# A change to a kernel

A Trainium2 kernel in raw Bass. Each change is traced through the code before it is run; then its result is given, and at the end why.

## The inputs

From the reference program:

~~~python
kernel_name = 'mk_decoder_postln_d1_seqx_r4_ecc4c3'
~~~

The reference program's inputs, by name, type and shape:

~~~text
x: float32 [32, 256, 256]
ctx_1024: float32 [32, 120, 256]
fside_1xSxS2_0: float32 [1, 256, 120]
L0_attn_Wq: float32 [256, 256]
L0_attn_Wk: float32 [16, 256]
L0_attn_Wv: float32 [16, 256]
L0_xattn_W1: float32 [256, 256]
L0_xattn_b1: float32 [256]
L0_xattn_W2: float32 [256, 256]
L0_xattn_b2: float32 [256]
L0_ffn_Wg: float32 [8, 256]
L0_ffn_W1: float32 [8, 1024, 256]
L0_ffn_b1: float32 [8, 1024]
L0_ffn_Wo: float32 [256, 512]
L0_ffn_bo: float32 [256]
~~~

## The kernel

This version passes the check below. Parts that the changes do not touch are left out, as marked.

~~~python
from contextlib import ExitStack
import numpy as np
import concourse.bass as bass
from concourse import mybir
F32 = mybir.dt.float32
BF16 = mybir.dt.bfloat16
F32R = mybir.dt.float32r
U32 = mybir.dt.uint32
ALU = mybir.AluOpType
ACT = mybir.ActivationFunctionType
AX = mybir.AxisListType
P = 128
# ... lines 13 to 15 left out
KROWS = 96
MROWS = 3
class Step:
    def __init__(self, j, r):
        self.j, self.r = j, r
    def back(self, k):
        return Step(self.j, self.r - k)
    @property
    def fixed(self):
# ... lines 25 to 37 left out
def attention(nc, ctx, io, dram):
    B, S, D = io["x"].shape
    SC = io["context"].shape[1]
    NH = 16
    DK = D // NH
    DC = D // P
    QC = S // P
    E = io["wg_t"].shape[1]
    UNITS = 16
    SELF_SCALE = DK ** -0.5
    CROSS_SCALE = D ** -0.5
    GROUP = 4 * SC
    NGROUP = B // 4
    STRIDE = dram["stride"]
    def sb(name, shape, dt=F32):
        return ctx.enter_context(nc.sbuf_tensor(name, shape, dt))
    def ps(name, shape, dt=F32):
# ... lines 55 to 60 stand in the diff
    neg_one = sb("neg_one", [P, QC])
    eps_c = sb("eps_c", [P, QC])
    one_c = sb("one_c", [P, 1])
    wq = sb("wq", [P, DC, D])
    wk = sb("wk", [P, DC, KROWS])
    wv = sb("wv", [P, DC, DK])
    wg = sb("wg", [P, DC, E])
# ... lines 68 to 99 stand in the diff
    xres = sb("xres", [P, 2, QC, D])
    y1 = sb("y1", [P, 2, QC, D])
# ... lines 102 to 137 left out
    before = sb("before", [P, P], BF16)
# ... lines 139 to 143 left out
    base = dram["base"]
    psS = ps("psS", [P, 2, 512])
    psT = ps("psT", [P, 2, 512])
    psO = ps("psO", [P, 2, 512])
# ... lines 148 to 154 stand in the diff
        "dispatched0", "dispatched1",
        "q_projected", "kv_projected", "max_scored", "m_transposed", "scored", "pv_done", "att_transposed",
        "x1_transposed", "cross_scored", "cprob_transposed", "cross_out", "x2_transposed", "gate_scored", "counted",
        "q1_cast", "kv_cast", "k_mid", "m_copied", "exp_done", "att_copied", "x1t_copied", "cross_exp",
# ... lines 159 to 164 left out
    sm = {n: sem(n) for n in names}
    def wait(eng, name, value):
        if isinstance(value, int) and value <= 0:
            return
        eng.wait_ge(sm[name], value)
# ... lines 170 to 172 left out
    def active(b):
        return not b.fixed or 0 <= b.n < B
    def clamp(b):
        return Step(0, B - 1) if b.fixed and b.n >= B else b
    def pipeline(eng, step):
        for r in range(8):
            step(Step(0, r))
        with eng.Fori(2, B // 4) as j:
            for r in range(4):
# ... lines 182 to 208 stand in the diff
                sp.dma_start(xt[:, b.s2], io["x_t"][bass.ds(b.n, 1)].rearrange("o (c p) s -> p (o c) s", p=P)
# ... lines 210 to 215 stand in the diff
                sp.dma_start(dram["sum"][0:B * S, :].rearrange("(b s) d -> b s d", s=S)[bass.ds(b.n, 1)].rearrange("o (c p) d -> p (o c) d", p=P), x2[:, b.s2, :, 0:D]
                             ).then_inc(sm[f"x2_stored{b.s2}"], 16)
            b = t.back(3)
            if active(b):
                wait(sp, "y1_ready", done(b.back(2)))
                sp.dma_start(xres[:, b.s2], io["x"][bass.ds(b.n, 1)].rearrange("o (c p) d -> p (o c) d", p=P)
# ... lines 222 to 228 left out
            if active(b):
                wait(sp, "m_copied", done(b))
                sp.dma_start(qstack[KROWS:KROWS + MROWS, b.s4], mrows[:, b.s2]).then_inc(sm[f"m_stacked{b.s2}"], 16)
            b = t
            if active(b):
                wait(sp, "q1_cast", done(b))
                wait(sp, "q_split", done(b, 2))
                sp.dma_start(dram["q"][b.s2].rearrange("t (c p) s -> p t c s", p=P), qpart[:, b.s2]
                             ).then_inc(sm["q_stored"], 16)
                wait(sp, "q_stored", done(b, 16))
                wait(sp, "scored", done(b.back(4), UNITS))
                for i, part in enumerate(QPART):
# ... lines 241 to 246 stand in the diff
    @block.gpsimd
    def _(pool):
# ... lines 249 to 271 left out
        pool.tensor_copy(ident_b[:, :], ident[:, :]).then_inc(sm["consts_made"], 1)
# ... lines 273 to 280 left out
        def step(t):
            b7, b6, b4 = t.back(7), t.back(6), t.back(4)
            if active(b6):
                wait(pool, "slots_ready", done(b7))
                rstd(b6, "var2_ready", mv2, vare2, nmean2, rstd2, shift2, "rstd2_ready")
            if active(b7):
                if not active(b6):
                    wait(pool, "slots_ready", done(b7))
                for c in range(QC):
                    for k in range(2):
                        pool.indirect_dma_start(
                            out=dram["lists"], out_offset=bass.IndirectOffsetOnAxis(
                                ap=slots[:, b7.s2, 2 * c + k:2 * c + k + 1], axis=0),
                            in_=x2[:, b7.s2, c, :], in_offset=None).then_inc(sm[f"dispatched{b7.s2}"], 16)
            b = t
            if active(b):
                wait(pool, "q_rest", done(b))
                wait(pool, "q_stored", done(b.back(2), 16))
                pool.tensor_tensor(qpart[:, b.s2, 1], qrest[:, b.s2], one_c[:, :].unsqueeze(2).to_broadcast([P, DC, S]),
                                   ALU.mult).then_inc(sm["q_split"], 1)
                wait(pool, "q_split", 2 * b.n + 1)
                pool.tensor_tensor(qpart[:, b.s2, 2], qrest[:, b.s2], qpart[:, b.s2, 1], ALU.subtract
                                   ).then_inc(sm["q_split"], 1)
            if active(b4):
                wait(pool, "att_normed", done(b4, 2))
                wait(pool, f"xres_loaded{b4.s2}", 16 * b4.half + 16)
                pool.tensor_tensor(y1[:, b4.s2], att[:, b4.s2], xres[:, b4.s2], ALU.add).then_inc(sm["y1_ready"], 1)
                rstd(b4, "var1_ready", mv1, vare1, nmean1, rstd1, shift1, "rstd1_ready")
        pipeline(pool, step)
        for s in range(2):
            pool.wait_ge(sm[f"dispatched{s}"], 2 * QC * 16 * (B // 2))
# ... lines 312 to 353 stand in the diff
        bank_b = {"q_projected": ("q_rest", 0, 1, 1), "x2_transposed": ("x2t_copied", 6, 1, 1),
                  "gate_scored": ("gate_link", 6, 7, 1), "kv_projected": ("k_rest", 0, 1, 1),
                  "cprob_transposed": ("cprobt_copied", 5, 1, 1), "counted": ("slot_link", 6, 3, 1)}
        def bank_read(bank, t, use):
            order = list(bank)
            i = order.index(use)
            for k in range(len(order)) if t.fixed else ((i - 1) % len(order),):
# ... lines 361 to 374 left out
        def pv(b, w):
            g, kc = w // 2, w % 2
            wait(pe, "exp_done", UNITS * b.n + 4 * w + 4)
            if kc == 0:
                wait(pe, "att_copied", 2 * b.n + g - 1)
            for i in range(4):
                last = mm(psO[32 * i:32 * i + 32, g, :], vaug[:, b.s4, kc, :], probs[:, (4 * w + i) % PT, :],
                          start=kc == 0, stop=kc == 1)
            last.then_inc(sm["pv_done"], 1)
# ... lines 384 to 389 stand in the diff
                    wait(pe, "x1_ready", done(b5))
                    bank_read(bank_a, t, "x1_transposed")
                    for c in range(QC):
                        for k in range(DC):
                            last = nc.tensor.transpose(psA[:, k * S + c * P:k * S + (c + 1) * P],
# ... lines 395 to 422 left out
                if u == 6 and active(b2):
                    wait(pe, "m_split", done(b2))
# ... lines 425 to 473 left out
                if active(b1):
                    if u == 0:
                        wait(pe, f"q_stacked{b1.s2}", 6 * 16 * (b1.half + 1))
                        wait(pe, "k_split", done(b1))
                    wait(pe, "max_reduced", UNITS * b1.n + u - 1)
# ... lines 479 to 484 left out
                if active(b3):
# ... lines 486 to 488 left out
                    wait(pe, "exp_done", UNITS * b3.n + u - 1)
                    heads = qstack[0:KROWS + MROWS, b3.s4, 8 * g + i:8 * g + i + 5:4, :]
                    mm(psT[:, u % 2, :], kstack[0:KROWS + MROWS, b3.s4, kc * P:(kc + 1) * P], heads,
# ... lines 492 to 516 stand in the diff
                last = nc.scalar.activation(x[:, b.s2, c, 0:D], y[:, b.s2, c, :], ACT.Identity,
                                            scale=rs[:, b.s2, c:c + 1], bias=shift[:, b.s2, c:c + 1])
            last.then_inc(sm[name], 1)
        def copy_att(b, g):
            wait(act, "pv_done", 4 * b.n + 2 * g + 2)
            wait(act, "att_transposed", 2 * b.n + g - 1)
            copy(att_t[:, g, :], psO[:, g, :]).then_inc(sm["att_copied"], 1)
# ... lines 524 to 529 stand in the diff
                    norm(x1, rstd1, shift1, y1, b5, "rstd1_ready", "x1_ready")
                if u == 2 and active(b4):
                    copy_att(b4, 1)
                if u == 2 and active(b5):
                    wait(act, "x1_transposed", done(b5))
                    wait(act, "cross_scored", done(b5.back(2)))
                    copy(x1t[:, b5.s2].rearrange("p c s -> p (c s)"), psA[:, :]).then_inc(sm["x1t_copied"], 1)
                if u == 3 and active(t):
                    wait(act, "q_projected", done(t))
                    wait(act, "q_stored", done(t.back(2), 16))
                    copy(qpart[:, t.s2, 0].rearrange("p c s -> p (c s)"), psB[:, :]).then_inc(sm["q1_cast"], 1)
# ... lines 541 to 545 left out
                if u == 6 and active(b6):
                    wait(act, "x2_transposed", done(b6))
                    wait(act, "gate_scored", done(b6.back(2)))
                    copy(x2t[:, b6.s2].rearrange("p c s -> p (c s)"), psB[:, :]).then_inc(sm["x2t_copied"], 1)
                if u == 7 and active(b2):
                    wait(act, "m_transposed", done(b2))
                    wait(act, f"m_stacked{b2.s2}", 16 * b2.half)
                    copy(mrows[:, b2.s2], psA[0:MROWS * NH * QC, 0:P // 2].bitcast(BF16)).then_inc(sm["m_copied"], 1)
# ... lines 554 to 562 left out
                if u == 10 and active(t):
                    wait(act, "kv_projected", done(t))
                    wait(act, "pv_done", 4 * (t.n - 3))
                    wait(act, "scored", UNITS * (t.n - 3))
                    copy(vaug[:, t.s4, :, 0:DK], psB[:, S:S + QC * DK].rearrange("p (c d) -> p c d", c=QC))
                    copy(kstack[0:KROWS, t.s4], psB[0:KROWS, 0:S]).then_inc(sm["kv_cast"], 1)
# ... lines 569 to 577 left out
                if u == 12 and active(t):
                    wait(act, "k_rest", done(t))
                    copy(kstack[32:64, t.s4], krest[32:64, t.s2])
                    copy(ksmall[64:80, t.s2], krest[64:80, t.s2]).then_inc(sm["k_mid"], 1)
                if u == 13 and active(b5):
                    wait(act, "cprob_transposed", done(b5))
                    wait(act, "cross_out", done(b5.back(2)))
                    copy(cprob_t[:, b5.s2], psB[0:SC, 0:S]).then_inc(sm["cprobt_copied"], 1)
                if active(b3):
                    wait(act, "scored", UNITS * b3.n + u + 1)
                    if u % 4 == 0:
                        wait(act, "pv_done", 4 * b3.n + u // 4 - 1)
                    nc.scalar.activation(probs[:, u % PT, :], psT[:, u % 2, :], ACT.Exp, scale=SELF_SCALE
# ... lines 591 to 610 stand in the diff
        def stats(y, out, b, name):
# ... lines 612 to 620 left out
        def att_reciprocal(b, g):
            view, rec = att_view(b, g)
            wait(dve, "att_transposed", 2 * b.n + g + 1)
            v.reciprocal(rec, view[:, :, :, DK]).then_inc(sm["den_ready"], 1)
# ... lines 625 to 631 left out
        def split_max(b, k):
            m, r, part = negmax[:, b.s2], mrest[:, b.s2], mpart[:, b.s2]
            if k == 0:
                wait(dve, "max_reduced", UNITS * (b.n + 1))
                wait(dve, "m_transposed", done(b.back(2)))
                v.tensor_copy(part[:, 0], m).then_inc(sm["m_link"], 1)
                return
            wait(dve, "m_link", 3 * b.n + k)
            if k == 1:
                v.tensor_tensor(r, m, part[:, 0], ALU.subtract).then_inc(sm["m_link"], 1)
            elif k == 2:
                v.tensor_copy(part[:, 1], r).then_inc(sm["m_link"], 1)
            else:
                v.tensor_tensor(part[:, 2], r, part[:, 1], ALU.subtract).then_inc(sm["m_split"], 1)
        def step(t):
# ... lines 647 to 652 stand in the diff
                    wait(dve, "gate_max", done(b6))
                if u == 13 and active(b4):
                    wait(dve, "stats1_ready", done(b4))
                if active(b1):
                    wait(dve, "max_scored", UNITS * b1.n + u + 1)
                    c, hp = u // 8, u % 8
                    v.tensor_reduce(negmax[:, b1.s2, 2 * hp:2 * hp + 2, c],
                                    psS[:, u % 2, :].rearrange("p (h k) -> p h k", h=2), AX.X, ALU.max, negate=True
# ... lines 661 to 671 left out
                if u == 1 and active(b7):
                    wait(dve, "slot_link", 3 * b7.n + 2)
                    v.tensor_reduce(slotf[:, b7.s2], chosen[:, b7.s2], AX.X, ALU.add).then_inc(sm["slot_link"], 1)
# ... lines 675 to 686 left out
                if u == 4 and active(b5):
                    wait(dve, "cross_scored", done(b5))
                    wait(dve, "cross_exp", done(b5.back(2)))
                    v.scalar_tensor_tensor(cscore[:, b5.s2], psA[:, 0:QC * SC].rearrange("p (c k) -> p c k", c=QC),
                                           CROSS_SCALE, mask[:, :, :], ALU.mult, ALU.add).then_inc(sm["score_link"], 1)
# ... lines 692 to 739 left out
                if u == 12 and active(b6):
                    wait(dve, "gate_exp", done(b6))
                    v.scalar_tensor_tensor(gden[:, b6.s2], gsum[:, b6.s2], GATE_EPS, gtop[:, b6.s2, :, 0], ALU.mult,
                                           ALU.add).then_inc(sm["gate_link"], 1)
# ... lines 744 to 759 left out
                if u == 14 and active(b5):
                    wait(dve, "crec_ready", done(b5))
                    wait(dve, "cross_out", done(b5))
                    for c in range(QC):
# ... lines 764 to 769 stand in the diff
                for c in range(QC):
# ... lines 771 to 773 left out
                if not b6.fixed or b6.n >= 2:
                    v.tensor_scalar(x2[:, b6.s2, :, D + E], x2[:, b6.s2, :, D + E], float(2 * S), None, ALU.add)
# ... lines 776 to 780 left out
                v.tensor_tensor(then, count[:, QC, :], now, ALU.add).then_inc(sm["slot_link"], 1)
        pipeline(dve, step)
def experts(nc, ctx, io, dram):
    base = dram["base"]
    T, D = dram["sum"].shape
    T -= P
    E, _, H2 = io["f1_t"].shape
    H = H2 // 2
    DC, HC = D // P, H // P
    ROW = D + E + 1
    STRIDE = dram["stride"]
    TILES = 2 * T // P + E
    def sb(name, shape, dt=F32):
        return ctx.enter_context(nc.sbuf_tensor(name, shape, dt))
# ... lines 795 to 807 stand in the diff
    upto = sb("upto", [P, E])
# ... lines 809 to 815 left out
    exp_tab = sb("exp_tab", [P, TILES], I32)
    pad_place = sb("pad_place", [P, E])
# ... lines 818 to 824 stand in the diff
    g = sb("g", [P, 2, H])
# ... lines 826 to 830 left out
    gt_hi = sb("gt_hi", [P, 2, HC * P], F32R)
    gt_lo = sb("gt_lo", [P, 2, HC * P], F32R)
# ... lines 833 to 835 left out
    psG = ps("psG", [P, 512])
# ... lines 837 to 843 stand in the diff
             "xet_rounded", "xet_split", "sig_ready", "gt_rounded", "gt_split",
             "hb_ready", "ha_ready", "g_ready", "yb_ready", "y_ready", "token_ready", "summed"]
    sm = {n: ctx.enter_context(nc.semaphore(n)) for n in names}
    def wait(eng, name, value):
        if isinstance(value, int) and value <= 0:
            return
        eng.wait_ge(sm[name], value)
    def done(i, per=1):
        return per * (i.n + 1)
    def active(i):
        return not i.fixed or 0 <= i.n < TILES
    def pipeline(eng, step):
        for r in range(8):
            step(Step(0, r))
        with eng.Fori(2, TILES // 4) as j:
            for r in range(4):
# ... lines 860 to 879 stand in the diff
        def step(t):
            if active(t):
                wait(sp, "y_ready", done(t.back(4)))
                row = sp.value_load(row_tab[0:1, bass.ds(t.n, 1)], min_val=0, max_val=E * STRIDE)
                sp.dma_start(xe[:, t.s4], dram["lists"][bass.ds(row, P), :]).then_inc(sm[f"xe_loaded{t.s4}"], 16)
        pipeline(sp, step)
    @block.gpsimd
    def _(pool):
        pool.memset(ident[:, :], 0.0)
        pool.memset(pad[:, :], 0.0).then_inc(sm["consts_made2"], 1)
# ... lines 890 to 893 left out
        pool.wait_ge(sm["consts_made2"], 1)
        pool.affine_select(out=ident[:, :], in_=ident[:, :], compare_op=ALU.not_equal, fill=1.0, base=0,
                           pattern=[[-1, P]], channel_multiplier=1)
        pool.iota(pad[:, ROW - 1:ROW], pattern=[[0, 1]], base=T, channel_multiplier=1,
                  allow_small_or_imprecise_dtypes=True).then_inc(sm["consts_made2"], 1)
        pool.wait_ge(sm["consts_made2"], 2)
        pool.dma_start(dram["lists"][E * STRIDE:E * STRIDE + P, :], pad[:, :]).then_inc(sm["pads_written"], 16)
        pool.dma_start(dram["sum"][T:T + P, :], pad[:, 0:D]).then_inc(sm["pads_written"], 16)
        pool.wait_ge(sm["pad_rows_ready"], 1)
# ... lines 903 to 908 stand in the diff
                wait(pool, "y_ready", done(o))
                wait(pool, "summed", 16 * o.n)
                wait(pool, "yb_ready", done(i))
                pool.tensor_tensor(y[:, i.s2], yb[:, i.s2], weight[:, i.s4].to_broadcast([P, D]), ALU.mult
                                   ).then_inc(sm["y_ready"], 1)
            if active(o):
                if o.fixed and not active(i):
                    wait(pool, "y_ready", done(o))
                    wait(pool, "summed", 16 * o.n)
                pool.indirect_dma_start(out=dram["sum"], out_offset=bass.IndirectOffsetOnAxis(
                    ap=token[:, o.s4:o.s4 + 1], axis=0), in_=y[:, o.s2], in_offset=None, compute_op=ALU.add
                    ).then_inc(sm["summed"], 16)
        pipeline(pool, step)
        pool.wait_ge(sm["summed"], 16 * TILES)
    @block.tensor
    def _(pe):
# ... lines 925 to 931 stand in the diff
                part = slice(k * P, (k + 1) * P)
                mm(out, hi[:, part], w_hi[:, k, columns], start=k == 0, stop=False)
                mm(out, hi[:, part], w_lo[:, k, columns], start=False, stop=False)
            lo_ready()
# ... lines 936 to 942 stand in the diff
                wait(pe, "xet_split", done(i.back(1)))
                for k in range(DC):
                    last = nc.tensor.transpose(psX[:, k * P:(k + 1) * P], xe[:, i.s4, k * P:(k + 1) * P], ident[:, :])
# ... lines 946 to 952 stand in the diff
                        lambda: wait(pe, "xet_split", done(i))).then_inc(sm["b_product"], 1)
            o = t.back(2)
            if active(o):
                wait(pe, "g_ready", done(o))
                wait(pe, "gt_split", done(o.back(1)))
                for k in range(HC):
                    last = nc.tensor.transpose(psG[:, k * P:(k + 1) * P], g[:, o.s2, k * P:(k + 1) * P], ident[:, :])
                last.then_inc(sm["g_transposed"], 1)
            if active(i):
# ... lines 962 to 967 stand in the diff
                product(psY[:, o.s2, 0:D], gt_hi[:, o.s2], gt_lo[:, o.s2], wo_hi, wo_lo, HC, slice(0, D),
                        lambda: wait(pe, "gt_split", done(o))).then_inc(sm["y_product"], 1)
        pipeline(pe, step)
    @block.scalar
    def _(act):
        copy = nc.scalar.copy
# ... lines 974 to 981 stand in the diff
                wait(act, "x_transposed", done(i))
                wait(act, "a_product", done(i.back(2)))
                copy(xet_hi[:, i.s2], psX[:, 0:D]).then_inc(sm["xet_rounded"], 1)
            o = t.back(2)
            if active(o):
                wait(act, "g_transposed", done(o))
                wait(act, "y_product", done(o.back(2)))
                copy(gt_hi[:, o.s2], psG[:, :]).then_inc(sm["gt_rounded"], 1)
            i = t.back(1)
            if active(i):
                wait(act, "hb_ready", done(i))
                wait(act, "g_ready", done(i.back(2)))
                nc.scalar.activation(sig[:, i.s2], hb[:, i.s2], ACT.Sigmoid).then_inc(sm["sig_ready"], 1)
        pipeline(act, step)
    @block.vector
    def _(dve):
        v = nc.vector
        links = 0
        def link(ins):
            nonlocal links
            links += 1
            ins.then_inc(sm["table_link"], 1)
            dve.wait_ge(sm["table_link"], links)
        dve.wait_ge(sm["consts_made2"], 2)
        last = base[:, 0, :]
        link(v.tensor_scalar(pad_place[:, :], last, partition[:, :], None, ALU.add))
        v.tensor_copy(pad_rows[:, :], pad_place[:, :]).then_inc(sm["pad_rows_ready"], 1)
# ... lines 1009 to 1018 left out
        for e in range(E):
            link(v.tensor_scalar(past[:, :], number[:, :], upto[:, e:e + 1], None, ALU.is_ge))
            link(v.scalar_tensor_tensor(rowf[:, :], past[:, :], skip[:, e:e + 1], rowf[:, :], ALU.mult, ALU.add))
            link(v.tensor_tensor(expf[:, :], expf[:, :], past[:, :], ALU.add))
        v.tensor_scalar(row_tab[:, :], rowf[:, :], float(E * STRIDE), None, ALU.min).then_inc(sm["tables_ready"], 1)
        v.tensor_scalar(exp_tab[:, :], expf[:, :], float(E - 1), None, ALU.min).then_inc(sm["tables_ready"], 1)
        dve.wait_ge(sm["tables_ready"], 2)
        dve.wait_ge(sm["wo_rounded"], 1)
# ... lines 1027 to 1039 stand in the diff
                wait(dve, "xet_rounded", done(x))
                v.tensor_tensor(xet_lo[:, x.s2], psX[:, 0:D], xet_hi[:, x.s2].bitcast(F32), ALU.subtract
                                ).then_inc(sm["xet_split"], 1)
            if active(i):
                e = dve.value_load(exp_tab[0:1, bass.ds(i.n, 1)], min_val=0, max_val=E - 1)
# ... lines 1045 to 1051 left out
                v.tensor_copy(weight[:, i.s4], xe[:, i.s4, bass.ds(e + D, 1)]).then_inc(sm["token_ready"], 1)
# ... lines 1053 to 1064 left out
            if active(o):
                wait(dve, "y_product", done(o))
                wait(dve, "y_ready", done(o.back(2)))
                v.tensor_tensor(yb[:, o.s2], psY[:, o.s2, 0:D], bo[:, :], ALU.add).then_inc(sm["yb_ready"], 1)
        pipeline(dve, step)
def final_norm(nc, ctx, io, dram):
    T, D = dram["sum"].shape
    T -= P
    QC = 4
    B = T // (P * QC)
    def sb(name, shape, dt=F32):
        return ctx.enter_context(nc.sbuf_tensor(name, shape, dt))
# ... lines 1077 to 1086 left out
    sm = {n: ctx.enter_context(nc.semaphore(n)) for n in names}
    def wait(eng, name, value):
        if isinstance(value, int) and value <= 0:
            return
        eng.wait_ge(sm[name], value)
    def active(b):
        return not b.fixed or 0 <= b.n < B
# ... lines 1094 to 1105 left out
    def _(sp):
        def step(t):
            if active(t):
                wait(sp, "normed", t.n - 3)
                sp.dma_start(total[:, t.s4], rows[bass.ds(t.n, 1)].rearrange("o p c d -> (o p) c d")
                             ).then_inc(sm[f"total_loaded{t.s4}"], 16)
        pipeline(sp, step)
    @block.scalar
    def _(act):
        def step(t):
            b = t.back(2)
            if active(b):
                wait(act, "normed", b.n + 1)
                act.dma_start(out[bass.ds(b.n, 1)].rearrange("o p c d -> (o p) c d"), result[:, b.s4]
                              ).then_inc(sm[f"result_stored{b.s4}"], 16)
        pipeline(act, step)
        for s in range(4):
            act.wait_ge(sm[f"result_stored{s}"], 16 * (B // 4))
    @block.gpsimd
    def _(pool):
# ... lines 1126 to 1128 left out
        def step(t):
            b = t.back(1)
            if active(b):
                wait(pool, "var3_ready", b.n + 1)
                pool.tensor_tensor(vare[:, b.s4], mv[:, b.s4, :, 1], eps_c[:, :], ALU.add).then_inc(sm["rstd3_ready"], 1)
                wait(pool, "rstd3_ready", 2 * b.n + 1)
                pool.tensor_tensor(rstd[:, b.s4], vare[:, b.s4], neg_half[:, :], ALU.pow).then_inc(sm["rstd3_ready"], 1)
        pipeline(pool, step)
    @block.vector
    def _(dve):
        v = nc.vector
        def step(t):
            if active(t):
                wait(dve, f"total_loaded{t.s4}", 16 * (t.j + t.r // 4) + 16)
                for c in range(QC):
                    last = v.bn_stats(stats[:, t.s4, c, :], total[:, t.s4, c, :])
                last.then_inc(sm["stats3_ready"], 1)
                wait(dve, "stats3_ready", t.n + 1)
            b = t.back(2)
            if active(b):
                wait(dve, "rstd3_ready", 2 * b.n + 2)
                wait(dve, f"result_stored{b.s4}", 16 * (b.j + b.r // 4))
                for c in range(QC):
                    last = v.tensor_scalar(result[:, b.s4, c, :], total[:, b.s4, c, :], mv[:, b.s4, c, 0:1],
                                           rstd[:, b.s4, c:c + 1], ALU.subtract, ALU.mult)
                last.then_inc(sm["normed"], 1)
            if active(t):
                for c in range(QC):
                    last = v.bn_aggr(mv[:, t.s4, c, :], stats[:, t.s4, c, :])
                last.then_inc(sm["var3_ready"], 1)
        pipeline(dve, step)
# ... lines 1160 to 1165 stand in the diff
        dram = {
            "q": nc.dram_tensor("q_parts", (2, 3, D, S), BF16, kind="Internal").ap(),
# ... lines 1168 to 1176 stand in the diff
def kernel(**inputs):
    from concourse import bacc
    from concourse.bass_utils import run_bass_kernel_spmd
    a = {k: np.asarray(v) for k, v in inputs.items()}
    D = a["x"].shape[2]
# ... lines 1182 to 1201 left out
    arrays, io = {}, {}
    for name, array in laid.items():
        array = np.ascontiguousarray(array)
        arrays[f"in_{name}"] = array
        io[name] = nc.dram_tensor(f"in_{name}", array.shape, mybir.dt.from_np(array.dtype), kind="ExternalInput").ap()
# ... lines 1207 to 1210 left out
~~~

## The check

Each version is built for the chip and then run in the instruction-level simulator with its race detector on. The run must end, and the outputs must be finite and agree with the reference within bounds. A version can fail by a data race, a semaphore race, a deadlock, NaN or inf, wrong values, a read of memory that it has not written, or a refusal by the build. The simulator fills memory that was never written with NaN and refuses most reads of bytes that still belong to an earlier tile.

## Change 1, to the kernel above

~~~diff
--- before.py
+++ after.py
@@ -55,6 +55,18 @@
         return ctx.enter_context(nc.psum_tensor(name, shape, dt))
     def sem(name):
         return ctx.enter_context(nc.semaphore(name))
+    qstack = sb("qstack", [P, 4, NH, S], BF16)
+    with (nc.sbuf_tensor("w1", [P, DC, D], F32) as w1, nc.sbuf_tensor("w2t", [P, DC, D], F32) as w2t,
+          nc.sbuf_tensor("wc", [P, DC, D], F32) as wc, nc.sbuf_tensor("gram", [P, DC, D], F32) as gram,
+          nc.sbuf_tensor("ctx_t", [P, DC, 2, GROUP], F32) as ctx_t):
+        pass
+    PT = 8
+    probs = sb("probs", [P, PT, 2 * S])
+    xt = sb("xt", [P, 2, DC, S])
+    qpart = sb("qpart", [P, 2, 3, DC, S], BF16)
+    qrest = sb("qrest", [P, 2, DC, S])
+    krest = sb("krest", [P, 2, S])
+    kstack = sb("kstack", [P, 4, S], BF16)
     ident = sb("ident", [P, P])
     ident_b = sb("ident_b", [P, P], BF16)
     neg_half = sb("neg_half", [P, QC])
@@ -68,32 +80,19 @@
     mask = sb("mask", [P, QC, SC])
     ones_row = sb("ones_row", [1, P])
     iota_e = sb("iota_e", [P, QC, E])
-    w1 = sb("w1", [P, DC, D])
-    w2t = sb("w2t", [P, DC, D])
     b1c = sb("b1c", [P, DC])
     b2c = sb("b2c", [P, DC])
-    wc = sb("wc", [P, DC, D])
     cvec = sb("cvec", [P, DC])
-    gram = sb("gram", [P, DC, D])
     uvec = sb("uvec", [P, DC])
     cc = sb("cc", [1, 1])
-    ctx_t = sb("ctx_t", [P, DC, 2, GROUP])
     keymap = sb("keymap", [P, DC, B * SC])
     keybias = sb("keybias", [1, B * SC])
-    xt = sb("xt", [P, 2, DC, S])
-    qpart = sb("qpart", [P, 2, 3, DC, S], BF16)
-    qrest = sb("qrest", [P, 2, DC, S])
-    krest = sb("krest", [P, 2, S])
     ksmall = sb("ksmall", [P, 2, S], BF16)
-    qstack = sb("qstack", [P, 4, NH, S], BF16)
-    kstack = sb("kstack", [P, 4, S], BF16)
     vaug = sb("vaug", [P, 4, QC, 32])
     negmax = sb("negmax", [P, 2, NH, QC])
     mrest = sb("mrest", [P, 2, NH, QC])
     mpart = sb("mpart", [P, 2, MROWS, NH, QC], BF16)
     mrows = sb("mrows", [MROWS * NH * QC, 2, P], BF16)
-    PT = 8
-    probs = sb("probs", [P, PT, 2 * S])
     att_t = sb("att_t", [P, 2, 2 * S])
     rden = sb("rden", [P, 2, QC * 8])
     att = sb("att", [P, 2, QC, D])
@@ -148,7 +147,7 @@
     psA = ps("psA", [P, 512])
     psB = ps("psB", [P, 512])
     names = [
-        "setup_loaded", "ctx_group_even", "ctx_group_odd", "consts_made", "wc_product", "c_product", "wc_copied", "gram_product",
+        "projections_loaded", "setup_loaded", "ctx_group_even", "ctx_group_odd", "consts_made", "wc_product", "c_product", "wc_copied", "gram_product",
         "gram_copied", "keymap_product", "keymap_copied",
         "xt_loaded0", "xt_loaded1", "xres_loaded0", "xres_loaded1", "ctxv_loaded0", "ctxv_loaded1",
         "q_stored", "q_stacked0", "q_stacked1", "m_stacked0", "m_stacked1", "x2_stored0", "x2_stored1",
@@ -182,27 +181,45 @@
                 step(Step(j, r))
         for r in range(7):
             step(Step(B // 4, r))
+    def load_context_group(eng, g):
+        name = "ctx_group_odd" if g % 2 else "ctx_group_even"
+        eng.dma_start(ctx_t[:, :, g % 2, :], io["context_t"][:, g * GROUP:(g + 1) * GROUP].rearrange("(c p) k -> p c k", p=P)
+                      ).then_inc(sm[name], 16)
+    def context_group(t, u):
+        places = [(0, UNITS)] * 2 + [(n, k) for n in (1, 2) for k in (3, 8, 13)]
+        return [g for g in range(NGROUP) if t.fixed and (t.n, u) == places[g]]
     block = ctx.enter_context(nc.Block())
     @block.sync
     def _(sp):
-        for dst, src in (
-            (wq, io["wq_t"].rearrange("(c p) o -> p c o", p=P)), (wv, io["wv_t"].rearrange("(c p) o -> p c o", p=P)),
-            (w1, io["w1"].rearrange("(c p) o -> p c o", p=P)), (w2t, io["w2_t"].rearrange("(c p) o -> p c o", p=P)),
-            (wg, io["wg_t"].rearrange("(c p) o -> p c o", p=P)), (mask, io["mask"].rearrange("(c p) k -> p c k", p=P)),
-        ):
-            sp.dma_start(dst[:, :, :], src).then_inc(sm["setup_loaded"], 16)
-        for dst, src in ((b1c, io["b1"]), (b2c, io["b2"])):
-            sp.dma_start(dst[:, :], src).then_inc(sm["setup_loaded"], 16)
+        for dst, src in ((wq, io["wq_t"].rearrange("(c p) o -> p c o", p=P)),
+                         (wv, io["wv_t"].rearrange("(c p) o -> p c o", p=P))):
+            sp.dma_start(dst[:, :, :], src).then_inc(sm["projections_loaded"], 16)
         for k in range(KROWS // DK):
             sp.dma_start(wk[:, :, k * DK:(k + 1) * DK],
-                         io["wk_t"].rearrange("(c p) o -> p c o", p=P)).then_inc(sm["setup_loaded"], 16)
-        for g in range(NGROUP):
-            if g >= 2:
-                sp.wait_ge(sm["keymap_product"], g - 1)
-            name = "ctx_group_odd" if g % 2 else "ctx_group_even"
-            sp.dma_start(ctx_t[:, :, g % 2, :],
-                         io["context_t"][:, g * GROUP:(g + 1) * GROUP].rearrange("(c p) k -> p c k", p=P)
-                         ).then_inc(sm[name], 16)
+                         io["wk_t"].rearrange("(c p) o -> p c o", p=P)).then_inc(sm["projections_loaded"], 16)
+        def load_setup():
+            for dst, src in (
+                (w1, io["w1"].rearrange("(c p) o -> p c o", p=P)), (w2t, io["w2_t"].rearrange("(c p) o -> p c o", p=P)),
+                (wg, io["wg_t"].rearrange("(c p) o -> p c o", p=P)), (mask, io["mask"].rearrange("(c p) k -> p c k", p=P)),
+            ):
+                sp.dma_start(dst[:, :, :], src).then_inc(sm["setup_loaded"], 16)
+            for dst, src in ((b1c, io["b1"]), (b2c, io["b2"])):
+                sp.dma_start(dst[:, :], src).then_inc(sm["setup_loaded"], 16)
+            for g in range(2):
+                load_context_group(sp, g)
+        def load_experts(t):
+            H2 = dram["b1"].shape[1] // E
+            if t.n == B + 1:
+                sp.dma_start(dram["bo"][:, :], io["bo"].unsqueeze(0).to_broadcast([P, D])).then_inc(dram["biases_loaded"], 16)
+                for e in range(E):
+                    sp.dma_start(dram["b1"][:, e * H2:(e + 1) * H2], io["f1_b"][e].unsqueeze(0).to_broadcast([P, H2])
+                                 ).then_inc(dram["biases_loaded"], 16)
+            if t.n == B + 3:
+                wait(sp, "pv_done", 4 * B)
+                wait(sp, "exp_done", UNITS * B)
+                for e in range(E):
+                    sp.dma_start(dram["w1_raw"][:, :, e * H2:(e + 1) * H2], io["f1_t"][e].rearrange("(c p) h -> p c h", p=P)
+                                 ).then_inc(dram["w1_loaded"][e], 16)
         def load_xt(b):
             if active(b):
                 wait(sp, "kv_projected", done(b.back(2)))
@@ -210,6 +227,8 @@
                              ).then_inc(sm[f"xt_loaded{b.s2}"], 16)
         def step(t):
             load_xt(t)
+            if t.fixed and t.n == 0:
+                load_setup()
             b = t.back(6)
             if active(b):
                 wait(sp, "x2_ready", done(b))
@@ -241,6 +260,8 @@
                     sp.dma_start(qstack[i * DK:(i + 1) * DK, b.s4],
                                  dram["q"][b.s2, part].rearrange("(h d) s -> d h s", d=DK)
                                  ).then_inc(sm[f"q_stacked{b.s2}"], 16)
+            if t.fixed:
+                load_experts(t)
         pipeline(sp, step)
         for s in range(2):
             sp.wait_ge(sm[f"x2_stored{s}"], 16 * (B // 2))
@@ -312,42 +333,44 @@
     @block.tensor
     def _(pe):
         mm = nc.tensor.matmul
-        pe.wait_ge(sm["setup_loaded"], 16 * (8 + KROWS // DK))
-        for oc in range(DC):
+        pe.wait_ge(sm["projections_loaded"], 16 * (2 + KROWS // DK))
+        pe.wait_ge(sm["consts_made"], 1)
+        def fold_projections():
+            pe.wait_ge(sm["setup_loaded"], 16 * 6)
+            for oc in range(DC):
+                for k in range(DC):
+                    last = mm(psO[:, oc, 0:D], w2t[:, k, oc * P:(oc + 1) * P], w1[:, k, :], start=k == 0,
+                              stop=k == DC - 1)
+            last.then_inc(sm["wc_product"], 1)
+            for oc in range(DC):
+                for k in range(DC):
+                    last = mm(psT[:, 0, oc:oc + 1], w2t[:, k, oc * P:(oc + 1) * P], b1c[:, k:k + 1], start=k == 0,
+                              stop=k == DC - 1)
+            last.then_inc(sm["c_product"], 1)
+            pe.wait_ge(sm["wc_copied"], 2)
+            for ic in range(DC):
+                for k in range(DC):
+                    mm(psO[:, ic, 0:D], wc[:, k, ic * P:(ic + 1) * P], wc[:, k, :], start=k == 0, stop=k == DC - 1)
+            for ic in range(DC):
+                for k in range(DC):
+                    mm(psT[:, 1, ic:ic + 1], wc[:, k, ic * P:(ic + 1) * P], cvec[:, k:k + 1], start=k == 0,
+                       stop=k == DC - 1)
             for k in range(DC):
-                last = mm(psS[:, oc, 0:D], w2t[:, k, oc * P:(oc + 1) * P], w1[:, k, :], start=k == 0, stop=k == DC - 1)
-        last.then_inc(sm["wc_product"], 1)
-        for oc in range(DC):
-            for k in range(DC):
-                last = mm(psT[:, 0, oc:oc + 1], w2t[:, k, oc * P:(oc + 1) * P], b1c[:, k:k + 1], start=k == 0,
-                          stop=k == DC - 1)
-        last.then_inc(sm["c_product"], 1)
-        pe.wait_ge(sm["wc_copied"], 2)
-        for ic in range(DC):
-            for k in range(DC):
-                mm(psS[:, ic, 0:D], wc[:, k, ic * P:(ic + 1) * P], wc[:, k, :], start=k == 0, stop=k == DC - 1)
-        for ic in range(DC):
-            for k in range(DC):
-                mm(psT[:, 1, ic:ic + 1], wc[:, k, ic * P:(ic + 1) * P], cvec[:, k:k + 1], start=k == 0,
-                   stop=k == DC - 1)
-        for k in range(DC):
-            last = mm(psO[0:1, 0, 0:1], cvec[:, k:k + 1], cvec[:, k:k + 1], start=k == 0, stop=k == DC - 1)
-        last.then_inc(sm["gram_product"], 1)
-        pe.wait_ge(sm["gram_copied"], 2)
-        for g in range(NGROUP):
+                last = mm(psA[0:1, 0:1], cvec[:, k:k + 1], cvec[:, k:k + 1], start=k == 0, stop=k == DC - 1)
+            last.then_inc(sm["gram_product"], 1)
+            pe.wait_ge(sm["gram_copied"], 2)
+        def map_contexts(g):
             pe.wait_ge(sm["ctx_group_odd" if g % 2 else "ctx_group_even"], 16 * (g // 2 + 1))
             if g >= 1:
                 pe.wait_ge(sm["keymap_copied"], 3 * g)
             for ic in range(DC):
                 for k in range(DC):
-                    mm(psS[:, ic, 0:GROUP], gram[:, k, ic * P:(ic + 1) * P], ctx_t[:, k, g % 2, :],
+                    mm(psO[:, ic, 0:GROUP], gram[:, k, ic * P:(ic + 1) * P], ctx_t[:, k, g % 2, :],
                        start=k == 0, stop=k == DC - 1)
             for k in range(DC):
                 last = mm(psT[0:1, 0, 0:GROUP], uvec[:, k:k + 1], ctx_t[:, k, g % 2, :], start=k == 0,
                           stop=k == DC - 1)
             last.then_inc(sm["keymap_product"], 1)
-        pe.wait_ge(sm["keymap_copied"], 3 * NGROUP)
-        pe.wait_ge(sm["consts_made"], 1)
         bank_a = {"x1_transposed": ("x1t_copied", 5, 1, 1), "cross_scored": ("score_link", 5, 1, 1),
                   "m_transposed": ("m_copied", 2, 1, 1), "att_transposed0": ("att_normed", 4, 2, 1),
                   "att_transposed1": ("att_normed", 4, 2, 2), "cross_out": ("y2_ready", 5, 1, 1)}
@@ -384,6 +407,8 @@
         def step(t):
             b1, b2, b3, b4, b5, b6 = (t.back(k) for k in range(1, 7))
             for u in range(UNITS):
+                for g in context_group(t, u):
+                    map_contexts(g)
                 if u == 1 and active(b4):
                     pv(b4, 3)
                 if u == 1 and active(b5):
@@ -492,25 +517,34 @@
                        start=True, stop=True).then_inc(sm["scored"], 1)
                     if u % 4 == 1 and u > 4:
                         pv(b3, u // 4 - 1)
+            if t.fixed and t.n == 0:
+                fold_projections()
+            for g in context_group(t, UNITS):
+                map_contexts(g)
+            if t.fixed and t.n == 3 - 1:
+                wait(pe, "keymap_copied", 3 * NGROUP)
         pipeline(pe, step)
     @block.scalar
     def _(act):
         copy = nc.scalar.copy
         act.wait_ge(sm["consts_made"], 1)
-        act.wait_ge(sm["wc_product"], 1)
-        for oc in range(DC):
-            last = copy(wc[:, oc, :], psS[:, oc, 0:D])
-        last.then_inc(sm["wc_copied"], 1)
-        act.wait_ge(sm["gram_product"], 1)
-        for ic in range(DC):
-            last = copy(gram[:, ic, :], psS[:, ic, 0:D])
-        last.then_inc(sm["gram_copied"], 1)
-        act.wait_ge(sm["gram_copied"], 2)
-        for g in range(NGROUP):
+        def copy_projections():
+            act.wait_ge(sm["wc_product"], 1)
+            for oc in range(DC):
+                last = copy(wc[:, oc, :], psO[:, oc, 0:D])
+            last.then_inc(sm["wc_copied"], 1)
+            act.wait_ge(sm["gram_product"], 1)
+            for ic in range(DC):
+                last = copy(gram[:, ic, :], psO[:, ic, 0:D])
+            last.then_inc(sm["gram_copied"], 1)
+            act.wait_ge(sm["gram_copied"], 2)
+        def copy_keymap(g):
             act.wait_ge(sm["keymap_product"], g + 1)
             for ic in range(DC):
-                nc.scalar.activation(keymap[:, ic, g * GROUP:(g + 1) * GROUP], psS[:, ic, 0:GROUP], ACT.Identity,
+                nc.scalar.activation(keymap[:, ic, g * GROUP:(g + 1) * GROUP], psO[:, ic, 0:GROUP], ACT.Identity,
                                      bias=uvec[:, ic:ic + 1]).then_inc(sm["keymap_copied"], 1)
+            if g + 2 < NGROUP:
+                load_context_group(act, g + 2)
         def norm(x, rs, shift, y, b, ready, name):
             wait(act, ready, done(b, 3))
             for c in range(QC):
@@ -524,6 +558,8 @@
         def step(t):
             b2, b3, b4, b5, b6 = (t.back(k) for k in range(2, 7))
             for u in range(UNITS):
+                for g in context_group(t, u):
+                    copy_keymap(g)
                 if u == 0 and active(b5):
                     wait(act, "y2_ready", done(b5.back(2)))
                     wait(act, "x1_transposed", done(b5.back(2)))
@@ -591,20 +627,25 @@
                                          ).then_inc(sm["exp_done"], 1)
                     if u == 11:
                         copy_att(b3, 0)
+            if t.fixed and t.n == 0:
+                copy_projections()
+            for g in context_group(t, UNITS):
+                copy_keymap(g)
         pipeline(act, step)
     @block.vector
     def _(dve):
         v = nc.vector
         v.memset(kstack[KROWS:KROWS + MROWS], 1.0)
         dve.wait_ge(sm["consts_made"], 1)
-        dve.wait_ge(sm["setup_loaded"], 16 * (8 + KROWS // DK))
-        dve.wait_ge(sm["c_product"], 1)
-        v.tensor_tensor(cvec[:, :], psT[:, 0, 0:DC], b2c[:, :], ALU.add).then_inc(sm["wc_copied"], 1)
-        dve.wait_ge(sm["gram_product"], 1)
-        v.tensor_copy(uvec[:, :], psT[:, 1, 0:DC])
-        v.tensor_copy(cc[:, :], psO[0:1, 0, 0:1]).then_inc(sm["gram_copied"], 1)
-        dve.wait_ge(sm["gram_copied"], 2)
-        for g in range(NGROUP):
+        def copy_vectors():
+            dve.wait_ge(sm["setup_loaded"], 16 * 6)
+            dve.wait_ge(sm["c_product"], 1)
+            v.tensor_tensor(cvec[:, :], psT[:, 0, 0:DC], b2c[:, :], ALU.add).then_inc(sm["wc_copied"], 1)
+            dve.wait_ge(sm["gram_product"], 1)
+            v.tensor_copy(uvec[:, :], psT[:, 1, 0:DC])
+            v.tensor_copy(cc[:, :], psA[0:1, 0:1]).then_inc(sm["gram_copied"], 1)
+            dve.wait_ge(sm["gram_copied"], 2)
+        def copy_keybias(g):
             dve.wait_ge(sm["keymap_product"], g + 1)
             v.tensor_scalar(keybias[:, g * GROUP:(g + 1) * GROUP], psT[0:1, 0, 0:GROUP], cc[:, :], None, ALU.add
                             ).then_inc(sm["keymap_copied"], 1)
@@ -647,6 +688,8 @@
             b1, b2, b4, b5, b6, b7 = (t.back(k) for k in (1, 2, 4, 5, 6, 7))
             gate = lambda k: dve.wait_ge(sm["gate_link"], done(b6, 7, k))
             for u in range(UNITS):
+                for g in context_group(t, u):
+                    copy_keybias(g)
                 if u == 1 and active(b6):
                     wait(dve, "stats2_ready", done(b6))
                 if u == 9 and active(b6):
@@ -764,6 +807,10 @@
                         last = v.scalar_tensor_tensor(y2[:, b5.s2, c, :], psA[:, c * D:(c + 1) * D],
                                                       crec[:, b5.s2, c:c + 1], x1[:, b5.s2, c, :], ALU.mult, ALU.add)
                     last.then_inc(sm["y2_ready"], 1)
+            if t.fixed and t.n == 0:
+                copy_vectors()
+            for g in context_group(t, UNITS):
+                copy_keybias(g)
             if active(b6):
                 gate(7)
                 wait(dve, "hot_ready", done(b6))
@@ -795,13 +842,12 @@
     def ps(name, shape, dt=F32):
         return ctx.enter_context(nc.psum_tensor(name, shape, dt))
     I32 = mybir.dt.int32
+    w1_lo = sb("w1_lo", [P, DC, E * H2], F32R)
     ident = sb("ident2", [P, P])
     w1_hi = sb("w1_hi", [P, DC, E * H2], F32R)
-    w1_lo = sb("w1_lo", [P, DC, E * H2], F32R)
-    b1 = sb("f_b1", [P, E * H2])
+    w1_raw, b1, bo = dram["w1_raw"], dram["b1"], dram["bo"]
     wo_hi = sb("wo_hi", [P, HC, D], F32R)
     wo_lo = sb("wo_lo", [P, HC, D], F32R)
-    bo = sb("f_bo", [P, D])
     cnt = sb("cnt", [P, E])
     cnti = sb("cnti", [P, E], I32)
     ntile = sb("ntile", [P, E])
@@ -818,7 +864,7 @@
     pad_rows = sb("pad_rows", [P, E], U32)
     pad = sb("pad", [P, ROW])
     partition = sb("partition", [P, 1])
-    with nc.sbuf_tensor("w1_raw", [P, 2, DC, H2], F32) as w1_raw, nc.sbuf_tensor("wo_raw", [P, HC, D], F32) as wo_raw:
+    with nc.sbuf_tensor("wo_raw", [P, HC, D], F32) as wo_raw:
         pass
     xe = sb("xe", [P, 4, ROW])
     hb = sb("hb", [P, 2, H])
@@ -837,7 +883,7 @@
     psHa = ps("psHa", [P, 2, 512])
     psHb = ps("psHb", [P, 2, 512])
     psY = ps("psY", [P, 2, 512])
-    names = ["weights_loaded", "wo_loaded", "w1_loaded0", "w1_loaded1", "consts_made2", "pads_made", "pads_written", "table_link", "tables_ready", "pad_rows_ready",
+    names = ["wo_loaded", "w1_split_pool", "consts_made2", "pads_made", "pads_written", "table_link", "tables_ready", "pad_rows_ready",
              "xe_loaded0", "xe_loaded1", "xe_loaded2", "xe_loaded3",
              "x_transposed", "b_product", "a_product", "g_transposed", "y_product",
              "w1_rounded", "w1_split", "wo_rounded", "wo_split",
@@ -860,20 +906,16 @@
                 step(Step(j, r))
         for r in range(4):
             step(Step(TILES // 4, r))
+    POOL_SPLITS = (1, 4, 6)
+    def split_w1(ops, eng, e, name):
+        part = slice(e * H2, (e + 1) * H2)
+        eng.wait_ge(sm["w1_rounded"], e + 1)
+        ops.tensor_tensor(w1_lo[:, :, part], w1_raw[:, :, part], w1_hi[:, :, part].bitcast(F32), ALU.subtract
+                          ).then_inc(sm[name], 1)
     block = ctx.enter_context(nc.Block())
     @block.sync
     def _(sp):
-        sp.dma_start(bo[:, :], io["bo"].unsqueeze(0).to_broadcast([P, D])).then_inc(sm["weights_loaded"], 16)
         sp.dma_start(wo_raw[:, :, :], io["wo_t"].rearrange("(c p) d -> p c d", p=P)).then_inc(sm["wo_loaded"], 16)
-        for e in range(E):
-            if e >= 2:
-                sp.wait_ge(sm["w1_split"], e - 1)
-            sp.dma_start(w1_raw[:, e % 2], io["f1_t"][e].rearrange("(c p) h -> p c h", p=P)
-                         ).then_inc(sm[f"w1_loaded{e % 2}"], 16)
-        for e in range(E):
-            sp.dma_start(b1[:, e * H2:(e + 1) * H2], io["f1_b"][e].unsqueeze(0).to_broadcast([P, H2])
-                         ).then_inc(sm["weights_loaded"], 16)
-        sp.wait_ge(sm["w1_split"], E)
         sp.wait_ge(sm["wo_split"], 1)
         sp.wait_ge(sm["tables_ready"], 2)
         sp.wait_ge(sm["pads_written"], 16 * (E + 2))
@@ -903,6 +945,8 @@
         for e in range(E):
             pool.indirect_dma_start(out=dram["lists"], out_offset=bass.IndirectOffsetOnAxis(
                 ap=pad_rows[:, e:e + 1], axis=0), in_=pad[:, :], in_offset=None).then_inc(sm["pads_written"], 16)
+        for e in POOL_SPLITS:
+            split_w1(pool, pool, e, "w1_split_pool")
         def step(t):
             i, o = t.back(2), t.back(3)
             if active(i):
@@ -925,7 +969,8 @@
         mm = nc.tensor.matmul
         pe.wait_ge(sm["consts_made2"], 2)
         pe.wait_ge(sm["tables_ready"], 2)
-        pe.wait_ge(sm["w1_split"], E)
+        pe.wait_ge(sm["w1_split"], E - len(POOL_SPLITS))
+        pe.wait_ge(sm["w1_split_pool"], len(POOL_SPLITS))
         pe.wait_ge(sm["wo_split"], 1)
         def product(out, hi, lo, w_hi, w_lo, chunks, columns, lo_ready):
             for k in range(chunks):
@@ -936,7 +981,13 @@
             for k in range(chunks):
                 last = mm(out, lo[:, k * P:(k + 1) * P], w_hi[:, k, columns], start=False, stop=k == chunks - 1)
             return last
-        def step(t):
+        def load_expert(i):
+            return pe.value_load(exp_tab[0:1, bass.ds(i.n, 1)], min_val=0, max_val=E - 1)
+        ahead = []
+        def step(t):
+            i = t.back(1)
+            if active(i):
+                e = ahead.pop() if ahead else load_expert(i)
             i = t
             if active(i):
                 wait(pe, f"xe_loaded{i.s4}", 16 * (i.j + i.r // 4) + 16)
@@ -946,7 +997,6 @@
                 last.then_inc(sm["x_transposed"], 1)
             i = t.back(1)
             if active(i):
-                e = pe.value_load(exp_tab[0:1, bass.ds(i.n, 1)], min_val=0, max_val=E - 1)
                 wait(pe, "xet_rounded", done(i))
                 wait(pe, "hb_ready", done(i.back(2)))
                 product(psHb[:, i.s2, :], xet_hi[:, i.s2], xet_lo[:, i.s2], w1_hi, w1_lo, DC, bass.ds(e * H2 + H, H),
@@ -962,6 +1012,8 @@
                 wait(pe, "ha_ready", done(i.back(2)))
                 product(psHa[:, i.s2, :], xet_hi[:, i.s2], xet_lo[:, i.s2], w1_hi, w1_lo, DC, bass.ds(e * H2, H),
                         lambda: None).then_inc(sm["a_product"], 1)
+            if active(i) and active(t) and t.r % 4 != 3:
+                ahead.append(load_expert(t))
             if active(o):
                 wait(pe, "gt_rounded", done(o))
                 wait(pe, "yb_ready", done(o.back(2)))
@@ -974,8 +1026,8 @@
         act.wait_ge(sm["wo_loaded"], 16)
         copy(wo_hi[:, :, :], wo_raw[:, :, :]).then_inc(sm["wo_rounded"], 1)
         for e in range(E):
-            act.wait_ge(sm[f"w1_loaded{e % 2}"], 16 * (e // 2 + 1))
-            copy(w1_hi[:, :, e * H2:(e + 1) * H2], w1_raw[:, e % 2]).then_inc(sm["w1_rounded"], 1)
+            act.wait_ge(dram["w1_loaded"][e], 16)
+            copy(w1_hi[:, :, e * H2:(e + 1) * H2], w1_raw[:, :, e * H2:(e + 1) * H2]).then_inc(sm["w1_rounded"], 1)
         def step(t):
             i = t
             if active(i):
@@ -1027,13 +1079,11 @@
         v.tensor_tensor(wo_lo[:, :, :], wo_raw[:, :, :], wo_hi[:, :, :].bitcast(F32), ALU.subtract
                         ).then_inc(sm["wo_split"], 1)
         for e in range(E):
-            block_e = slice(e * H2, (e + 1) * H2)
-            dve.wait_ge(sm["w1_rounded"], e + 1)
-            v.tensor_tensor(w1_lo[:, :, block_e], w1_raw[:, e % 2], w1_hi[:, :, block_e].bitcast(F32), ALU.subtract
-                            ).then_inc(sm["w1_split"], 1)
-        dve.wait_ge(sm["w1_split"], E)
+            if e not in POOL_SPLITS:
+                split_w1(v, dve, e, "w1_split")
+        dve.wait_ge(sm["w1_split"], E - len(POOL_SPLITS))
         dve.wait_ge(sm["wo_split"], 1)
-        dve.wait_ge(sm["weights_loaded"], 16 * (1 + E))
+        dve.wait_ge(dram["biases_loaded"], 16 * (1 + E))
         def step(t):
             x, i, o = t, t.back(1), t.back(2)
             if active(x):
@@ -1160,6 +1210,7 @@
 def decoder_layer(nc, io, out):
     B, S, D = io["x"].shape
     E = io["wg_t"].shape[1]
+    H2 = io["f1_b"].shape[1]
     T = B * S
     stride = T + P
     with ExitStack() as ctx:
@@ -1168,9 +1219,15 @@
             "sum": nc.dram_tensor("sums", (T + P, D), F32, kind="Internal").ap(),
             "lists": nc.dram_tensor("lists", (E * stride + P, D + E + 1), F32, kind="Internal").ap(),
             "base": ctx.enter_context(nc.sbuf_tensor("base", [P, 2, E], F32)),
+            "b1": ctx.enter_context(nc.sbuf_tensor("f_b1", [P, E * H2], F32)),
+            "bo": ctx.enter_context(nc.sbuf_tensor("f_bo", [P, D], F32)),
+            "biases_loaded": ctx.enter_context(nc.semaphore("biases_loaded")),
+            "w1_loaded": [ctx.enter_context(nc.semaphore(f"w1_loaded{e}")) for e in range(E)],
             "stride": stride,
             "out": out,
         }
+        with nc.sbuf_tensor("w1_raw", [P, D // P, E * H2], F32) as w1_raw:
+            dram["w1_raw"] = w1_raw
         for phase in (attention, experts, final_norm):
             with ExitStack() as own:
                 phase(nc, own, io, dram)
~~~

### Trace

1. Hunks in order.
 - Attention SBUF: `qstack` moves first; `w1`, `w2t`, `wc`, `gram`, `ctx_t` open and close; then `probs`, `xt`, `qpart`, `qrest`, `krest`, `kstack`.
 - Semaphores: `projections_loaded` added; `setup_loaded` shrinks to six DMAs.
 - SP: setup loads go into step 0, and expert biases and `w1_raw` load at t.n = B+1 and B+3.
 - PE, ACT, DVE: setup becomes functions run in steps 0 to 2, on `psO`, `psT` and `psA` instead of `psS`; ACT issues later context loads.
 - Experts: `w1_lo` moves first; `w1_raw`, `b1`, `bo` come from `dram`; Pool splits blocks 1, 4, 6; the PE loads the expert index ahead.
 - `decoder_layer`: new tensors and semaphores; `w1_raw` opened and closed before the phases.

2. Sizes. The printed slices give DK = 16 (six `wk` copies, factor 6 in `q_stacked`), so D = 256 and DC = 2. `psA` viewed as DC·S = 512 columns gives S = 256, QC = 2. `psG` holds HC·P, so H = 512, H2 = 1024. `places` has eight entries, so NGROUP can be at most 8; B = 32 is used below.

3. Which bytes does the setup group share? `w1`, `w2t`, `wc`, `gram` take 2048 bytes each, 8192. `ctx_t` takes 2·2·4·SC·4 = 64·SC. `cprob_t` comes from `psB[0:SC, ...]`, so SC ≤ 128 and `ctx_t` ≤ 8192. The group is at most 16384 bytes, and `probs` is 8·512·4 = 16384. So only `probs` covers it; `xt`, which SP fills at step 0, does not.

4. When is `probs` first written? By the Exp under `if active(b3)`, so at t.n = 3, after `wait(act, "scored", ...)`. The PE posts `scored` in step 3, after `wait(pe, "keymap_copied", 3 * NGROUP)` at the end of step 2. That count is two ACT increments and one DVE increment per group: 24 for 8 groups. All reads of `gram` and `ctx_t` and all context loads lie behind it, since every map first waited for its load. That orders the reuse.

5. Setup counts. `projections_loaded`: `wq`, `wv` and six `wk` make 8, matching `2 + KROWS // DK`. `setup_loaded`: `w1`, `w2t`, `wg`, `mask`, `b1c`, `b2c` make 6, and PE and DVE wait 16·6. PE reads `wg` and DVE reads `mask` in steps after those waits. Remaining readers in left-out lines cannot be checked.

6. PSUM of the setup at step 0. `fold_projections` runs after the unit loop of t.n = 0. `psO` is next used by `pv` and `psT` by scoring, both from t.n = 3. `psA` takes `cvec·cvec`; the bank_a uses start with `m_transposed` at b2, so t.n = 2. DVE copies `psA[0:1, 0:1]` before `gram_copied`, for which the PE waits to reach 2. `psO` is rewritten for the gram only after `wc_copied` 2. Group maps rewrite `psO` and `psT` bank 0 only after `keymap_copied` 3·g. No engine reads one of these banks while the PE writes it. The max scores of step 1 use `psS`, which the setup no longer touches.

7. Can context loads overwrite live data? SP loads g = 0, 1. ACT loads g+2 after `keymap_product` ≥ g+1, posted by the last matmul reading that slot. The Trainium skill states that matmuls complete in program order, so the slot is free. The PE waits 32 on `ctx_group_even` for g = 2; the second 16 is issued only after the first was consumed, so the two DMAs cannot mix their counts.

8. Do the interleaved maps deadlock? Step 0: PE maps 0, then for map 1 waits `keymap_copied` 3, supplied by ACT and DVE at the end of their own step 0. Step 1, u = 3: PE needs count 6 and the load ACT issued after group 0. DVE at u = 3 waits product 3, which the PE gives before its own unit-3 score; DVE's earlier waits need `max_scored` up to u = 2 only. At u = 8 PE needs 9, at u = 13 it needs 12, from ACT and DVE at u = 3 and 8. In step 2, ACT's u = 7 wait needs `m_transposed`, and ACT must pass it to copy g = 6 at u = 8, needed by PE at u = 13. The printed m block sits at `u == 6` on the PE, ahead of that. The final wait for 24 needs ACT and DVE at u = 13; ACT's u = 10 and u = 12 waits depend on kv work whose PE and DVE unit lines are left out, but nothing printed puts it after the end of step 2. No cycle appears.

9. Which bytes does `w1_raw` cover during attention? 2·8·1024·4 = 65536 from the start of the attention stack: `qstack` 32768, `probs` 16384, `xt` 4096, `qpart` 6144, `qrest` 4096, `krest` 2048. These sum to 65536; `kstack` lies just past it. All six must be dead at t.n = 35.

10. SP waits `pv_done` 4·B and `exp_done` 16·B. All `probs` reads are behind `pv_done`. `qstack` is read by scoring, behind `exp_done` through `scored`. `xt` is read by PE projections at t ≤ 31, earlier in PE order. `qpart` leaves by DMAs that SP waited for with `q_stored`. Pool reads of `qrest` end at `q_split`, waited by SP. `krest`: ACT's copies precede its last Exp in a strict FIFO; DVE's part ends at `k_split`, for which the PE waits. SP's own stacking DMAs are consumed through `q_stacked` waits on the PE; the `m_stacked` consumer is in lines left out. SP at step 35 blocks on work of PE and ACT at steps 34 and 35, for which SP has already issued the loads. So this neither races nor hangs on the printed lines.

11. Experts: what now lies over `w1_raw`? `w1_lo` is the first `sb` of that phase, at the same start, 65536 bytes, same layout. So `split_w1` works in place, element onto itself. ACT read block e before `w1_rounded` e+1, which each splitter waits for; ACT waited `w1_loaded[e]` 16. Different blocks are disjoint. Is a Pool subtract legal here? Both inputs and output are in SBUF, with no PSUM operand. VectorE fp32 `tensor_tensor` has no two-port mode, so in-place halves do not collide.

12. Counts and removed waits. Vector splits 5 blocks, Pool 3; PE waits 5 and 3. SP drops `w1_split`, but its `xe` loads overlay only `wo_raw`, and `wo_split` stays in front of them. Biases: one `bo` and eight `b1` DMAs, 16·9, waited by DVE, in tensors that live through all phases. The ACT loop waits for loads only, so Pool's split loop ends.

13. PE index prefetch: r = 1 loads index 0 and pushes 1; r = 2 pops it; r = 3 pops 2 and pushes nothing; r = 4 loads 3. The loop body begins and ends with `ahead` empty, and TILES = 136 divides by 4. In the tail `active(t)` is false, so nothing is left over. `e` is always for `t.back(1)`.

14. Space: `b1` and `bo` add about 33 KiB in attention, the overlay returns 12 to 16 KiB; the printed tensors stay well under the 208 KiB usable.

15. Nothing found fails. The riskiest access is the expert load into the still-running attention buffers, closed by `wait(sp, "pv_done", 4 * B)` with `exp_done`. Remaining doubt is in left-out unit lines and builder checks on the Pool F32R output. The forecast is a pass.

Verdict before the run: it passes the check (chance of passing: 85 in 100).

### Result

The version passed the check.

## Why change 1 passed

A near version read memory that it had not written, or went out of bounds:

~~~text
RuntimeError: Attempt to read data for sbuf tensor w1_raw (id: 9) accessed memory that's potentially conflicting with
  - ident2 (line 841, 
~~~

From that version to this one:

~~~diff
--- before.py
+++ after.py
@@ -843,6 +843,6 @@
         return ctx.enter_context(nc.psum_tensor(name, shape, dt))
     I32 = mybir.dt.int32
+    w1_lo = sb("w1_lo", [P, DC, E * H2], F32R)
     ident = sb("ident2", [P, P])
-    w1_lo = sb("w1_lo", [P, DC, E * H2], F32R)
     w1_hi = sb("w1_hi", [P, DC, E * H2], F32R)
     w1_raw, b1, bo = dram["w1_raw"], dram["b1"], dram["bo"]
~~~

The easiest place to break is the handover of `w1_raw` to the experts. `with nc.sbuf_tensor("w1_raw", ...)` opens after `base`, `b1` and `bo` and closes before the phases. Its address range is therefore free for each phase's first tensors, while its data must survive until `copy(w1_hi[...], w1_raw[...])` and `split_w1` have read it.

The line that keeps this right is `w1_lo = sb("w1_lo", [P, DC, E * H2], F32R)`, placed ahead of `ident`. It has the same start, shape and 4-byte elements, so it covers exactly `w1_raw`. Its only printed writer is `split_w1`, which replaces each element by its own remainder, after `w1_rounded` reaches e+1. Blocks of different e are disjoint, so the three Pool blocks and the vector blocks do not touch each other.

In the near version `ident` comes first and takes 128·4 = 512 bytes per partition at the start of `w1_raw`. `pool.memset(ident[:, :], 0.0)` waits for nothing printed before it in that phase. The message names exactly that pair: a read of `w1_raw` conflicting with `ident2`. `w1_lo` also slid 512 bytes, so splits would land on other elements' sources (not run separately). The rule, that most reads of bytes now belonging to another tensor are refused, comes from the check and the message.

During attention, SP's waits on `pv_done` and `exp_done` guard the other end.

On a chip. No chip run of this version is shown, and a pass in the simulator leaves that open.

The trace in hindsight. Step 11 decided it: `w1_lo` first, "at the same start, 65536 bytes, same layout", makes the split in place; the near version shows that this order matters. Step 15 ranks the attention-side load as the riskiest access, whereas the near run failed on the experts side. The recount agrees: the six attention tensors sum to 65536, the context count is 24, the bias wait is 144. B = 32 (step 2) and the E = 8 used in step 9 stand in the printed input shapes. Steps 5, 8 and 10 lean on left-out unit lines, and step 14's "well under" is a guess without a total. The result settles, for the checker, the doubts about the Pool operation with F32R output, space and left-out lines.

To carry over. When a tensor is freed early so that its data outlives its allocation, check which tensor the next phase declares first. It must be written only after each old element in its bytes is read; if it is written in place, as by `split_w1`, it must also match the old start and layout.
